# A change to a kernel

A Trainium2 kernel in raw Bass. Each change is traced through the code before it is run; then its result is given, and at the end why.

## The inputs

From the reference program:

~~~python
kernel_name = 'mk_flamingo_gated_d2_seqx_r8_421dc9'
~~~

The reference program's inputs, by name, type and shape:

~~~text
x: float32 [4, 256, 256]
ctx_1024: float32 [4, 256, 128]
mask_BxS2_bf1: bool [4, 256]
g_xattn: float32 [2]
g_ffn: float32 [2]
L0_xattn_in_proj_w: float32 [256, 128]
L0_xattn_conv_w: float32 [256, 1, 4]
L0_xattn_conv_b: float32 [256]
L0_xattn_x_proj_w: float32 [40, 256]
L0_xattn_dt_proj_w: float32 [256, 8]
L0_xattn_dt_proj_b: float32 [256]
L0_xattn_A_log: float32 [256, 16]
L0_xattn_D: float32 [256]
L0_ffn_gate_w: float32 [64, 256]
L0_ffn_wg: float32 [64, 256, 96]
L0_ffn_wu: float32 [64, 256, 96]
L0_ffn_wd: float32 [64, 96, 256]
L1_xattn_Wq: float32 [256, 2048]
L1_xattn_Wk: float32 [128, 1024]
L1_xattn_Wv: float32 [128, 1024]
L1_xattn_Wo: float32 [2048, 256]
L1_ffn_w1: float32 [1024, 256]
L1_ffn_b1: float32 [1024]
L1_ffn_ln_g: float32 [1024]
L1_ffn_ln_b: float32 [1024]
L1_ffn_w2: float32 [256, 1024]
L1_ffn_b2: float32 [256]
~~~

## The kernel

This version passes the check below. Parts that the changes do not touch are left out, as marked.

~~~python
from contextlib import ExitStack
import concourse.bass as bass
from concourse import mybir
ALU = mybir.AluOpType
ACT = mybir.ActivationFunctionType
AX = mybir.AxisListType
F32 = mybir.dt.float32
F32R = mybir.dt.float32r
BF16 = mybir.dt.bfloat16
I32 = mybir.dt.int32
U32 = mybir.dt.uint32
U8 = mybir.dt.uint8
P = 128
class Chain:
    def __init__(self, engine, sem):
        self.engine, self.sem, self.base, self.n = engine, sem, 0, 0
# ... lines 17 to 19 left out
    def wait(self, back=0):
# ... lines 21 to 24 left out
B, L, H, DM = 4, 256, 256, 128
NT = B * L // P
NS, NCONV, DTR = 16, 4, 8
DT = H // P
E, K, CAP, I = 64, 8, 64, 96
# ... lines 30 to 35 left out
GROUP = 4
RING = 4
NG = E // GROUP
# ... lines 39 to 41 left out
def build_program(nc, t, out):
    with ExitStack() as ctx:
# ... lines 44 to 48 left out
        ps = ctx.enter_context(nc.psum_tensor("ps", [P, 8, 512], F32))
        xrows = nc.dram_tensor("token_rows", (B * L + 1, ROW), F32, kind="Internal").ap()
        eout = nc.dram_tensor("expert_out", (SLOTS + 1, H), F32, kind="Internal").ap()
        ident = sb("ident", [P, P])
# ... lines 53 to 55 left out
        through = sb("through", [P, P], BF16)
# ... lines 57 to 70 left out
        idx_x = sb("idx_x", [P, NG * 2], I32)
# ... lines 72 to 86 left out
        share = ebuf[:, 6 * H:8 * H].rearrange("p (c e) -> p c e", c=NT)
# ... lines 88 to 130 left out
        mqk, nvo, folded = [], [], []
        for pair, name in ((mqk, "mqk"), (nvo, "nvo")):
# ... lines 133 to 136 left out
        mqk = [m[:].rearrange("p n (a b) -> p n a b", a=2) for m in mqk]
        with ExitStack() as high_scope:
            eo_hi = sb("eo_hi", [P, 2, 2, H], F32R, high_scope)
        w1T = sb("w1T", [P, 2, FI], BF16)
        with ExitStack() as low_scope:
            eo_lo = sb("eo_lo", [P, 2, 2, H], F32R, low_scope)
# ... lines 143 to 148 left out
        results = [xn[:, 4:6, :], xn[:, 6:8, :], pexp[:].rearrange("p (q n) e -> p q (n e)", q=2)]
# ... lines 150 to 171 left out
        slot_tok = spent[:, 1536:1536 + NG * 2]
        slot_share = spent[:, 1568:1568 + 2 * RING].rearrange("p (s q) -> p s q", s=RING)
# ... lines 174 to 182 left out
        def gate_up_slot(g):
            if g == NG - 1:
# ... lines 185 to 192 left out
        G = sb("G", [P, 2, K, H])
# ... lines 194 to 201 left out
        qT = [sb(f"qT{k}", [P, 2, L], F32R) for k in range(2)]
# ... lines 203 to 220 left out
        xnT3 = [sb(f"xnT3_{k}", [P, 2, 2, L], F32R) for k in range(2)]
# ... lines 222 to 270 left out
        d_eo = [sem(f"d_eo{k}") for k in range(3)]
# ... lines 272 to 274 left out
        wabs_ready, summed, wtern_ready = sem("wabs_ready"), sem("summed"), sem("wtern_ready")
        wternT_in_psum, wternT_ready, mask_ready = sem("wternT_in_psum"), sem("wternT_ready"), sem("mask_ready")
        xeT_in_psum, xeT_ready, gu_done = sem("xeT_in_psum"), sem("xeT_ready"), sem("gu_done")
        sg_ready, hg_ready, turned_h = sem("sg_ready"), sem("hg_ready"), sem("turned_h")
        hT_ready, down_done, eo_ready = sem("hT_ready"), sem("down_done"), sem("eo_ready")
        d_gath = [[sem(f"d_gath{cc}{half}") for half in range(2)] for cc in range(2)]
        eo_hi_ready, eo_lo_ready = sem("eo_hi_ready"), sem("eo_lo_ready")
        combined, ve3_ready, rstd3_ready = sem("combined"), sem("ve3_ready"), sem("rstd3_ready")
        xn3_ready, xnT3_in_psum, xnT3_hi, xnT3_ready = (sem("xn3_ready"), sem("xnT3_in_psum"), sem("xnT3_hi"),
                                                        sem("xnT3_ready"))
        c_hi, c_ready, rows_ready = sem("c_hi"), sem("c_ready"), sem("rows_ready")
        q_done, q_hi, q_ready = sem("q_done"), sem("q_hi"), sem("q_ready")
# ... lines 287 to 289 left out
        av_done, o_hi, o_ready, o_added = sem("av_done"), sem("o_hi"), sem("o_ready"), sem("o_added")
        x3_ready = sem("x3_ready")
        f_var = [sem("f_var0"), sem("f_var1")]
        f_root = [sem("f_root0"), sem("f_root1")]
        f_q, f_qT_in_psum, f_qT, f_h_done = sem("f_q"), sem("f_qT_in_psum"), sem("f_qT"), sem("f_h_done")
        f_h, f_silu, f_hn, f_scaled = sem("f_h"), sem("f_silu"), sem("f_hn"), sem("f_scaled")
        f_act = sem("f_act")
        f_hq, f_hqT_in_psum, f_hqT, f_y, f_out = (sem("f_hq"), sem("f_hqT_in_psum"), sem("f_hqT"), sem("f_y"),
                                                  sem("f_out"))
        f_mean = sem("f_mean")
        f_front, f_back = sem("f_front"), sem("f_back")
        f_gated, f_rest, f_last = sem("f_gated"), sem("f_rest"), sem("f_last")
        comb_steps, ln_steps = sem("comb_steps"), sem("ln_steps")
        def feeds(slot):
            return [(f, slot - NH * (f + 1)) for f in range(B - 1) if 0 <= slot - NH * (f + 1) <= 27]
        block = ctx.enter_context(nc.Block())
        def wait_count(engine, s, n):
            if not isinstance(n, int) or n > 0:
# ... lines 308 to 313 stand in the diff
        def _(sp_):
            dma = sp_.dma_start
            dma(ctx_tm[:], t["ctx_1024"].rearrange("b (c p) d -> p (b c) d", p=P)).then_inc(d_ctx, 16)
            with nc.allow_non_contiguous_dma(reason="a few hundred values"):
                dma(win[:], t["L0_xattn_in_proj_w"].rearrange("(t p) d -> p t d", p=P)).then_inc(d_win, 16)
                dma(convw[:], t["L0_xattn_conv_w"].rearrange("(t p) a k -> p t (a k)", p=P)).then_inc(d_win, 16)
                dma(xpw[:], t["L0_xattn_x_proj_w"]).then_inc(d_small, 16)
                dma(dtw[:], t["L0_xattn_dt_proj_w"].rearrange("(t p) r -> p t r", p=P)).then_inc(d_small, 16)
                dma(gw_nat[:], t["L0_ffn_gate_w"]).then_inc(d_small, 16)
                dma(convb[:], t["L0_xattn_conv_b"].rearrange("(t p) -> p t", p=P)).then_inc(d_small, 16)
                dma(dtb[:], t["L0_xattn_dt_proj_b"].rearrange("(t p) -> p t", p=P)).then_inc(d_small, 16)
                dma(dskip[:], t["L0_xattn_D"].rearrange("(t p) -> p t", p=P)).then_inc(d_small, 16)
                dma(alog[:], t["L0_xattn_A_log"].rearrange("(t p) n -> p t n", p=P)).then_inc(d_small, 16)
                dma(gates[:, 0:2], t["g_xattn"].partition_broadcast(P)).then_inc(d_small, 16)
                dma(gates[:, 2:4], t["g_ffn"].partition_broadcast(P)).then_inc(d_small, 16)
            dma(x[:], t["x"].rearrange("b (c p) h -> p (b c) h", p=P)).then_inc(d_x, 16)
            dma(mk8[:].rearrange("p b l -> p (b l)"),
                t["mask"].rearrange("b l -> (b l)").partition_broadcast(P)).then_inc(d_mask, 16)
            sp_.wait_ge(zeros_ready, 1)
            dma(xrows[B * L:B * L + 1], zeros[:]).then_inc(d_zero, 16)
            dma(eout[SLOTS:SLOTS + 1], zeros[:, 0:H]).then_inc(d_zero, 16)
            def gate_up_load(g):
                slot = gate_up_slot(g)
                if g == RING:
                    sp_.wait_ge(wqT_in_psum, NKV)
                elif RING < g < NG - 1:
                    sp_.wait_ge(gu_done, g - RING + (g > 2 * RING))
# ... lines 341 to 344 left out
            def down_load(g):
                slot = g % RING if g < NG - 1 else RING
                if RING <= g < NG - 1:
                    sp_.wait_ge(down_done, g - RING + 1)
# ... lines 349 to 353 left out
            sp_.wait_ge(d_zero, 32)
            sp_.wait_ge(dt_ready, 2)
            sp_.wait_ge(dtlow_ready, 3)
            sp_.wait_ge(mask_ready, 1)
            dma(wk, t["L1_xattn_Wk"]).then_inc(d_kv, 16)
            dma(wvv, t["L1_xattn_Wv"]).then_inc(d_kv, 16)
            for j in range(2):
                dma(wq[:, :, j, :], t["L1_xattn_Wq"][P * j:P * j + P, :].rearrange("p (g n) -> p g n", g=NKV))\
                    .then_inc(d_qo, 16)
            dma(wo[:], t["L1_xattn_Wo"].rearrange("(h p) n -> p h n", p=P)).then_inc(d_qo, 16)
            gate_up_load(NG - 1)
            down_load(NG - 1)
            for hb in range(2):
                sp_.wait_ge(xn_ready, 4 * hb + 4)
                dma(xrows[512 * hb:512 * hb + 512, 0:H].rearrange("(c p) h -> p c h", p=P),
                    xn[:, 4 * hb:4 * hb + 4, :]).then_inc(d_rows, 16)
                sp_.wait_ge(chosen_ready, 2 * hb + 2)
                dma(xrows[512 * hb:512 * hb + 512, H:].rearrange("(c p) e -> p c e", p=P),
                    share[:, 4 * hb:4 * hb + 4, :]).then_inc(d_rows, 16)
            sp_.wait_ge(mn_done, NKV)
            sp_.wait_ge(d_ffn, 48)
# ... lines 375 to 381 stand in the diff
            for g in range(NG + 2):
                if g < RING:
                    gate_up_load(g + RING + 1)
                elif RING < g < NG - 1 - RING:
                    gate_up_load(g + RING)
                if 0 <= g - 2 < NG - 1 - RING:
                    down_load(g - 2 + RING)
                if g > 1:
                    put(g - 2)
            sp_.wait_ge(down_done, NG)
            sp_.wait_ge(combined, 2)
            for dst, name in ((b1v, "L1_ffn_b1"), (lng, "L1_ffn_ln_g"), (lnb, "L1_ffn_ln_b"), (b2v, "L1_ffn_b2")):
                dma(dst, t[name].partition_broadcast(P)).then_inc(d_kv, 16)
            out_rows = out.rearrange("b (c p) h -> b p c h", p=P)
            for b in range(B):
                if b + 1 < B:
                    sp_.wait_ge(f_out, b + 1)
                    dma(out_rows[b], yb).then_inc(d_out, 16)
            for k in range(2):
                sp_.wait_ge(f_out, B + k)
                dma(out_rows[B - 1][:, k], yb[:, k]).then_inc(d_out, 16)
            sp_.wait_ge(d_out, 16 * B + 16)
            for k in range(3):
                sp_.wait_ge(d_eo[k], 16 * ((NG + 2 - k) // 3))
            sp_.wait_ge(d_zero, 32)
        @block.gpsimd
        def _(pool):
            chain = Chain(pool, pool_steps)
            nc.gpsimd.memset(ident[:], 0.0).then_inc(pool_steps, 1)
# ... lines 411 to 415 left out
            chain.link(nc.gpsimd.affine_select(out=ident[:], in_=ident[:], compare_op=ALU.not_equal, fill=1.0, base=0,
                                               pattern=[[-1, P]], channel_multiplier=1))
            nc.gpsimd.tensor_copy(identb[:], ident[:]).then_inc(consts_ready, 1)
# ... lines 419 to 444 left out
            def normal_rows(c):
                pool.wait_ge(rstd_ready, 2)
                nc.gpsimd.tensor_scalar(xn[:, c, :], x[:, c, :], mv[:, c, 0:1], rstd[:, c:c + 1],
                                        ALU.subtract, ALU.mult).then_inc(xn_ready, 1)
# ... lines 449 to 476 left out
            def take_rows(g):
                if g >= RING:
                    pool.wait_ge(hg_ready, g - RING + 1)
# ... lines 480 to 490 left out
            for g in range(RING, NG):
                take_rows(g)
            def gather(b, cc, k):
                if cc == 0 and k == 0:
# ... lines 495 to 497 left out
                col = K * (2 * b + cc) + k
                nc.gpsimd.indirect_dma_start(
                    G[:, cc, k, :], None, eout,
                    bass.IndirectOffsetOnAxis(ap=idx_g[:, col:col + 1], axis=0),
                    bounds_check=SLOTS, oob_is_err=False).then_inc(d_gath[cc][2 * k // K], 16)
# ... lines 503 to 536 left out
            for k in range(3):
                pool.wait_ge(d_eo[k], 16 * ((NG + 2 - k) // 3))
# ... lines 539 to 585 left out
        def _(act):
# ... lines 587 to 589 left out
            for k in range(2):
                act.wait_ge(ctxT_in_psum, k + 1)
                A(ctxT[:, 2 * k:2 * k + 2, PAD:], bank(k).rearrange("p (b l) -> p b l", b=2), ACT.Copy)\
                    .then_inc(ctxT_ready, 1)
            act.wait_ge(winT_in_psum, 1)
            A(winT[:, 1, 0, :], bank(4)[:, 0:P], ACT.Copy).then_inc(winT_ready, 1)
            act.wait_ge(winT_in_psum, 2)
            A(winT[:, 0], bank(5).rearrange("p (k e) -> p k e", k=NCONV), ACT.Copy).then_inc(winT_ready, 1)
            act.wait_ge(d_small, 144)
            def gate_rows(hb):
                for c in range(4 * hb, 4 * hb + 4):
                    A(sz[:, c, :], x[:, c, :], ACT.Silu, scale=rstd[:, c:c + 1], bias=nmr[:, c:c + 1])
# ... lines 602 to 612 left out
            for rows in (slice(64, 128), slice(0, 32)):
                A(split[rows, :], xdbl[rows, :], ACT.Copy).then_inc(split_high, 1)
            A(tg[:], gates[:], ACT.Tanh).then_inc(tg_ready, 1)
            A(amat[:], alog[:], ACT.Exp).then_inc(tg_ready, 1)
            for d in range(DT):
# ... lines 618 to 620 left out
                A(sp[2 * d + 1][:], sp[2 * d][:], ACT.Exp, scale=-1.0).then_inc(sp_exp, 1)
# ... lines 622 to 627 left out
            def decay(hb, m, j):
# ... lines 629 to 632 left out
                A(bank(d).rearrange("p (b l) -> p b l", b=2)[:, :, 1:],
                  dtv[:, d, 512 * hb:512 * hb + 512].rearrange("p (b l) -> p b l", b=2)[:, :, 1:],
                  ACT.Exp, scale=amat[:, d, bass.ds(2 * m + j // 2, 1)]).then_inc(da_ready, 1)
            def copy_b(hb, m, k):
                act.wait_ge(b_spread, 16 * hb + 2 * m + k + 1)
                wait_count(act, pool_dbu, 32 * hb + 2 * (2 * m + k) - 2)
                A(brow[:, k, :], bank(4), ACT.Copy).then_inc(b_copied, 1)
# ... lines 640 to 644 left out
            def rows_turned(hb, k):
                act.wait_ge(xnT_in_psum, 2 * hb + k + 1)
                A(dtv[:, k, 512 * hb:512 * hb + 512], bank(6 + k if hb else 5), ACT.Copy).then_inc(xnT_ready, 1)
# ... lines 648 to 650 left out
            def take_folded(n):
                g, k = n % NKV, 1 - n // NKV
                act.wait_ge(mn_done, n + 1)
                A((mqk, nvo)[k][0][:, 2 * g:2 * g + 2].rearrange("p a b c -> p (a b c)" if k == 0 else "p a b -> p (a b)"),
                  bank((n + 2) % 4), ACT.Copy)
                A(folded[k][:, 2 * g:2 * g + 2].rearrange("p a b -> p (a b)"), bank((n + 2) % 4), ACT.Copy)\
# ... lines 657 to 674 left out
            for n, k in enumerate((2, 3, 0, 1)):
                act.wait_ge(kvT_in_psum, n + 1)
                dst = (wkT, wvT)[k // 2]
                A(dst[:, 4 * (k % 2):4 * (k % 2) + 4, :].rearrange("p a b -> p (a b)"), bank(k), ACT.Copy)\
# ... lines 679 to 687 left out
            def turned_wq(g):
# ... lines 689 to 691 left out
                A(wqT[:, g % 2].rearrange("p a b -> p (a b)"), bank(6 + g % 2), ACT.Copy).then_inc(wqT_ready, 1)
            turned_wq(0)
            for g in range(NKV):
                if g + 1 < NKV:
                    turned_wq(g + 1)
                if g == 1:
                    act.wait_ge(idx_in_psum, 1)
                    act.wait_ge(cum_read, 2)
                    A(pos, counts, ACT.Copy).then_inc(pos_ready, 1)
# ... lines 701 to 703 left out
            def turn(g):
                act.wait_ge(xeT_in_psum, g + 1)
                wait_count(act, gu_done, g - 1)
                A(xeT[:, g % 2].rearrange("p q k c -> p (q k c)"), bank(g % 2), ACT.Copy).then_inc(xeT_ready, 1)
            def gate(g):
                act.wait_ge(gu_done, g + 1)
                wait_count(act, hg_ready, g - 1)
                A(sg[:, g % 2], bank(2 + g % 2)[:, 0:4 * I].rearrange("p (q i) -> p q i", q=2)[:, :, 0:I], ACT.Silu)\
                    .then_inc(sg_ready, 1)
            def turned_rows(g):
                act.wait_ge(turned_h, g + 1)
                wait_count(act, down_done, g - 1)
                A(hT[:, g % 2, :], ps[0:I, 6, 0:2 * P], ACT.Copy).then_inc(hT_ready, 1)
            def take_out(g):
                act.wait_ge(down_done, g + 1)
                act.wait_ge(hg_ready, g + 1)
                wait_count(act, d_eo[g % 3], 16 * (g // 3))
                wait_count(act, eo_lo_ready, g - 1)
                for q in range(2):
                    last = A(results[g % 3][:, q, :], ps[:, 4 + g % 2, H * q:H * q + H], ACT.Copy,
                             scale=slot_share[:, g % RING, q:q + 1])
                last.then_inc(eo_ready, 1)
# ... lines 726 to 731 stand in the diff
            for g in range(NG):
                if g + 2 < NG:
                    turn(g + 2)
                if g + 1 < NG:
                    gate(g + 1)
# ... lines 737 to 743 stand in the diff
                dst = w1T[:, k, :] if k < 2 else w2T[:, 4 * k - 8:4 * k - 4, :].rearrange("p a b -> p (a b)")
                A(dst, bank((k + 1) % 4).bitcast(BF16), ACT.Copy).then_inc(wternT_ready, 1)
            def context_high(b):
                wait_count(act, s_done, NH * (b - 1))
                A(cT[0][:, b % 2], ctxT[:, b, PAD:], ACT.Copy).then_inc(c_hi, 1)
            def context_rows(b):
# ... lines 750 to 762 stand in the diff
                wait_count(act, p_ready, i - 1)
                for tt in range(2):
                    last = A(pr[:, h % 2, tt, :], sneg[:, h % 2, tt, :], ACT.Exp, scale=-1.0,
                             bias=smin[:, h % 2, tt:tt + 1], accum_out=psum_[:, h % 2, tt:tt + 1])
                last.then_inc(p_exp, 1)
            def turned_p(b, h):
                i = NH * b + h
                act.wait_ge(pT_in_psum, i + 1)
                wait_count(act, av_done, i - 1)
                A(pT[:, h % 2].rearrange("p a b -> p (a b)"), bank(4), ACT.Copy).then_inc(pT_ready, 1)
            def o_high(b, h):
                i = NH * b + h
                act.wait_ge(av_done, i + 1)
                wait_count(act, o_added, i - 1)
                A(oT[0][:, h % 2], bank(3 + 2 * (h % 2))[:, 0:L], ACT.Copy).then_inc(o_hi, 1)
            def preload(at, function):
                A(spare_act[:, at:at + 1], mhalf[:, 0:1], function)
            def turned(f):
                act.wait_ge(f_qT_in_psum, f + 1)
                A(xqT, bank(2).bitcast(BF16)[:, 0:2 * H], ACT.Copy).then_inc(f_qT, 1)
            def silu(f, k):
                act.wait_ge(f_h, 2 * f + k + 1)
                wait_count(act, f_act, 6 * f)
                A(tanhs[k], hbuf[:, k, :], ACT.Tanh, scale=0.5).then_inc(f_silu, 1)
            def gelu(f, k):
                act.wait_ge(f_gated, 2 * f + k + 1)
                A(hbuf[:, k, :], hbuf[:, k, :], ACT.Gelu, scale=0.5, accum_out=fsum[:, k:k + 1]).then_inc(f_act, 1)
# ... lines 790 to 798 left out
            def turned_hidden(f, k):
                act.wait_ge(f_hqT_in_psum, 2 * f + k + 1)
                A(hqT[:, FI * k:FI * k + FI], bank(7 - 5 * k).bitcast(BF16), ACT.Copy).then_inc(f_hqT, 1)
            def tail_turned(k):
                act.wait_ge(f_qT_in_psum, B + k)
                A(xqT[:, H * k:H * k + H], bank(k).bitcast(BF16)[:, 0:H], ACT.Copy).then_inc(f_qT, 1)
            def tail_tanh(k, n):
                act.wait_ge(f_h, 2 * B - 2 + 2 * k + n + 1)
                act.wait_ge(f_act, 6 * B - 6)
                A(tanhs[k][:, 512 * n:512 * n + 512], hbuf[:, k, 512 * n:512 * n + 512], ACT.Tanh, scale=0.5)\
                    .then_inc(f_silu, 1)
            def tail_gelu(k, n):
                act.wait_ge(f_gated, 2 * B - 2 + 2 * k + n + 1)
                part = hbuf[:, k, 512 * n:512 * n + 512]
                A(part, part, ACT.Gelu, scale=0.5, accum_out=fhalf[:, k, n:n + 1]).then_inc(f_act, 1)
            def tail_deviation(k):
                act.wait_ge(f_mean, B + k)
                act.wait_ge(f_act, 6 * B - 6 + 3 * k + 2)
                A(squared, hbuf[:, k, :], ACT.Square, bias=fmean[:, k:k + 1], accum_out=fdev[:, k:k + 1])\
                    .then_inc(f_act, 1)
            def tail_squares(k):
                act.wait_ge(f_hn, 2 * B - 2 + k + 1)
                act.wait_ge(f_act, 6 * B + k)
                A(squared, hbuf[:, k, :], ACT.Square, accum_out=fsq[:, k:k + 1]).then_inc(f_act, 1)
            def tail_rounded(n):
                act.wait_ge(f_scaled, 2 * B - 2 + n + 1)
                A(hq[:, 512 * n:512 * n + 512], hbuf[:, 0, 512 * n:512 * n + 512], ACT.Copy, bias=-MAGIC)\
                    .then_inc(f_hq, 1)
            def tail_turned_hidden(n):
                act.wait_ge(f_hqT_in_psum, 2 * B - 2 + n + 1)
# ... lines 829 to 837 stand in the diff
                if 3 <= slot < NH * B + 3:
                    turned_p((slot - 3) // NH, (slot - 3) % NH)
                if b + 1 < B:
                    if h == 13:
                        context_high(b + 1)
                for f, at in feeds(slot):
                    if at == 9 and f < B - 2:
                        turned(f)
                    if at == (12 if f < B - 2 else 10):
                        silu(f, 1)
                    if at == 12 and f == B - 2:
                        gelu(f, 0)
                        gelu(f, 1)
                    if at == 18 and f < B - 2:
                        squares(f, 1)
                    if at == 22 and f < B - 2:
                        turned_hidden(f, 0)
                    if at == (22 if f < B - 2 else 20):
# ... lines 856 to 875 left out
                if b + 1 < B:
                    if h == 13:
                        norm_high(b + 1)
                    if h == 14:
                        context_rows(b + 1)
# ... lines 881 to 911 left out
        def _(pe):
            pe.wait_ge(consts_ready, 1)
            pe.wait_ge(d_ctx, 16)
            for k in range(2):
                for j in range(4):
                    last = pe.transpose(ps[:, k, P * j:P * j + P], ctx_tm[:, 4 * k + j, :], ident[:])
                last.then_inc(ctxT_in_psum, 1)
            pe.wait_ge(d_win, 32)
            pe.transpose(ps[:, 4, 0:P], win[:, 1, :], ident[:]).then_inc(winT_in_psum, 1)
            pe.wait_ge(zeros_ready, 3)
            for k in range(NCONV):
                last = pe.transpose(ps[:, 5, P * k:P * k + P], wink[:, 0, k, :], ident[:])
# ... lines 924 to 938 left out
            for d in range(DT):
                pe.transpose(ps[:, 4, n_x * d:n_x * d + n_x], xpw[:, P * d:P * d + P], ident[0:n_x, 0:n_x])
            for d in range(DT):
                pe.transpose(ps[0:DTR, 5, P * d:P * d + P], dtw[:, d, :], ident[:])
            for d in range(2):
                last = pe.transpose(ps[:, 6, E * d:E * d + E], gw_nat[:, P * d:P * d + P], ident[0:E, 0:E])
# ... lines 945 to 970 left out
            def add_pair(hb, m, k):
                if hb and isinstance(m, int) and m + k == 0:
                    pe.wait_ge(y_read, 1)
                for j in (2 * k, 2 * k + 1):
                    i = 32 * hb + 4 * m + j
                    pe.wait_ge(hc_ready, i + 1)
                    pe.matmul(bank(2 + j % 2), ident[:], hc[:, j % 2, :], start=(isinstance(m, int) and m + k == 0),
                              stop=(isinstance(m, int) and m + k == NS // 2)).then_inc(y_added, 1)
            def turn_out(hb, b):
# ... lines 980 to 986 left out
                for lt in range(2):
                    for d in range(DT):
                        last = pe.transpose(ps[:, 4 + b if hb else 5, H * lt + P * d:H * lt + P * d + P],
                                            u[:, d, 512 * hb + L * b + P * lt:512 * hb + L * b + P * lt + P], ident[:])
                last.then_inc(yT_ready, 1)
            def turn_normal(hb, k):
# ... lines 993 to 995 left out
                for c in (2 * k, 2 * k + 1):
                    pe.wait_ge(xn_ready, 4 * hb + c + 1)
                    for d in range(2):
                        last = pe.transpose(ps[:, 6 + k if hb else 5, H * (c % 2) + P * d:H * (c % 2) + P * d + P],
                                            xn[:, 4 * hb + c, P * d:P * d + P], ident[:])
# ... lines 1001 to 1044 left out
            def turn_kv(k):
                src = (wk, wvv)[k // 2]
                for j in range(4):
                    at = P * (4 * (k % 2) + j)
                    last = pe.transpose(ps[:, k, P * j:P * j + P], src[:, at:at + P], ident[:])
# ... lines 1050 to 1108 left out
            def turn_wq(g):
                if g > 1:
                    pe.wait_ge(wqT_ready, g - 1)
                for hh in range(2):
                    for j in range(2):
                        last = pe.transpose(ps[:, 6 + g % 2, L * hh + P * j:L * hh + P * j + P],
                                            wq[:, g, j, P * hh:P * hh + P], ident[:])
# ... lines 1116 to 1131 left out
            def turn_rows(g):
                pe.wait_ge(d_xe[g % RING], 32 * (g // RING + 1))
                wait_count(pe, xeT_ready, g - 1)
                for q in range(2):
                    for k in range(2):
                        last = pe.transpose(ps[:, g % 2, 2 * P * q + P * k:2 * P * q + P * k + P],
                                            xe[:, g % RING, q, k:H:2], ident[:])
                last.then_inc(xeT_in_psum, 1)
            def gate_up(g):
# ... lines 1141 to 1146 left out
                wait_count(pe, hg_ready, g - 1)
# ... lines 1148 to 1156 left out
            def turn_h(g):
                pe.wait_ge(hg_ready, g + 1)
                wait_count(pe, hT_ready, g)
                for q in range(2):
                    last = pe.transpose(ps[0:I, 6, P * q:P * q + P], hg[:, g % 2, q, :], ident[:])
                last.then_inc(turned_h, 1)
            def down(g):
                slot = g % RING if g < NG - 1 else RING
                if RING <= g < NG - 1:
                    pe.wait_ge(down_landed[slot][0], down_landed[slot][1] + 16 * (g // RING))
                pe.wait_ge(hT_ready, g + 1)
                wait_count(pe, eo_ready, g - 1)
                for q in range(2):
                    for e in range(2):
                        last = pe.matmul(ps[CAP * e:CAP * e + CAP, 4 + g % 2, H * q:H * q + H],
                                         hT[:, g % 2, P * q + CAP * e:P * q + CAP * e + CAP],
                                         down_weights(slot)[0:I, 2 * q + e, :], start=True, stop=True)
                last.then_inc(down_done, 1)
            pe.wait_ge(mn_copied, 2 * NKV)
# ... lines 1176 to 1181 stand in the diff
                                             (eo_hi, eo_lo)[n][:, g % 2, q, :], start=(g + q + tt + n == 0),
                                             stop=(g == NG - 1 and q + tt + n == 3))
                last.then_inc(summed, 1)
            def turn_ternary(k):
                if k % 2 == 0:
                    pe.wait_ge(wtern_ready, k // 2 + 1)
                src = wtern[k // 2]
                for j in range(8):
                    if k < 2:
                        part, at = src[:, H * j + P * k:H * j + P * k + P], P * j
                    else:
                        part = src[:, FI * (j % 2) + P * (4 * (k - 2) + j // 2):][:, 0:P]
                        at = H * (j // 2) + P * (j % 2)
                    last = pe.transpose(bank((k + 1) % 4).bitcast(BF16)[:, at:at + P], part, identb[:])
                last.then_inc(wternT_in_psum, 1)
            pe.wait_ge(idx_x_ready, 2)
            turn_rows(0)
            gate_up(0)
            for g in range(NG + 3):
                if g + 1 < NG:
                    turn_rows(g + 1)
                if 0 < g < NG:
                    gate_up(g)
                if g == 0:
                    pe.wait_ge(wabs_ready, 1)
                    pe.matmul(ps[:, 7, 0:2], ones[:], wabs[:], start=True, stop=True).then_inc(summed, 1)
                if 1 <= g < NG + 1:
# ... lines 1209 to 1220 stand in the diff
                return pe.matmul(o, lhs[1], rhs[0], start=False, stop=stop)
# ... lines 1222 to 1244 stand in the diff
                i = NH * b + h
                pe.wait_ge(q_ready, i + 1)
                if h == 0:
                    pe.wait_ge(c_ready, b + 1)
                wait_count(pe, s_masked, i)
                for tt in range(2):
                    last = mm3(ps[:, 1, L * tt:L * tt + L],
                               [q[:, h % 2, P * tt:P * tt + P] for q in qT], [v[:, b % 2] for v in cT], True, True)
                last.then_inc(s_done, 1)
            def turn_p(b, h):
                i = NH * b + h
                pe.wait_ge(p_ready, i + 1)
                wait_count(pe, pT_ready, i)
                for st in range(2):
                    for tt in range(2):
                        last = pe.transpose(ps[:, 4, L * st + P * tt:L * st + P * tt + P],
                                            pn[:, h % 2, tt, P * st:P * st + P], ident[:])
                last.then_inc(pT_in_psum, 1)
# ... lines 1263 to 1272 left out
            def project(b, h):
# ... lines 1274 to 1277 left out
                for tt in range(2):
                    last = mm3(ps[:, 6, H * tt:H * tt + H], [v[:, h % 2, P * tt:P * tt + P] for v in oT],
# ... lines 1280 to 1315 left out
            def tail_turn_in(k):
                pe.wait_ge(f_q, B + k)
                pe.wait_ge((q_ready, s_masked)[k], NH * B)
# ... lines 1319 to 1399 left out
        def _(dve):
# ... lines 1401 to 1410 left out
            def taps(hb, between):
                dve.wait_ge(conv_done, hb + 1)
                found = bank(2 + hb).rearrange("p (b l) -> p b l", b=2)
                total = du[:, 1, 512 * hb:512 * hb + 512].rearrange("p (b l) -> p b l", b=2)
                chain.link(V.tensor_scalar(total, found, convw[:, 1, PAD:PAD + 1], None, ALU.mult))
                between()
                for k in range(PAD - 1, 0, -1):
                    back = PAD - k
                    chain.link(V.scalar_tensor_tensor(total[:, :, back:], found[:, :, 0:L - back], convw[:, 1, k:k + 1],
                                                      total[:, :, back:], ALU.mult, ALU.add))
                V.scalar_tensor_tensor(total[:, :, PAD:], found[:, :, 0:L - PAD], convw[:, 1, 0:1],
# ... lines 1422 to 1457 left out
            chain.link(V.tensor_tensor(rest[64:128, :], xdbl[64:128, :], split[64:128, :], ALU.subtract))
            chain.link(V.tensor_copy(split[64:128, :], rest[64:128, :]))
            chain.link(V.tensor_tensor(rest[96:128, :], rest[96:128, :], split[96:128, :], ALU.subtract))
# ... lines 1461 to 1466 left out
            for d in range(DT):
                dve.wait_ge(sp_u, d + 1)
                chain.step(V.scalar_tensor_tensor(sp[2 * d + 1][:], sp[2 * d][:], -1.0, sp[2 * d + 1][:],
                                                  ALU.add, ALU.subtract))
            chain.wait()
            for d in range(DT):
                dve.wait_ge(sp_ln, d + 1)
                chain.link(V.tensor_tensor(dtv[:, d], dtv[:, d], sp[2 * d + 1][:], ALU.subtract))
# ... lines 1475 to 1524 left out
            def lower_logits(hb):
# ... lines 1526 to 1528 left out
                V.tensor_tensor(lsub[:], logits, nmax[:].unsqueeze(2).to_broadcast([P, 4, E]), ALU.subtract)\
# ... lines 1530 to 1540 left out
            def shares(hb):
# ... lines 1542 to 1544 left out
                V.tensor_tensor(share[:, half, :], pexp[:, half, :], wtop[:].unsqueeze(2).to_broadcast([P, 4, E]),
                                ALU.mult).then_inc(chosen_ready, 1)
            def cum_out(hb):
# ... lines 1548 to 1551 left out
                chain.link(V.tensor_scalar(eights, whole, 3.5, 8 * MAGIC, ALU.subtract, ALU.add))
                V.tensor_scalar(counts[:, half, :], whole, CAP + 2.0, None, ALU.min)
                V.scalar_tensor_tensor(below[:, half, :], eights, 8 * MAGIC, whole, ALU.subtract, ALU.subtract)\
# ... lines 1555 to 1565 left out
            def picks_of_slots():
                V.memset(none_b, 0.0)
                V.tensor_reduce(own_pick, ident[:].rearrange("p (b e) -> p e b", e=16), AX.X, ALU.add)
                V.tensor_reduce(pair_pick, ident[:].rearrange("p (b j e) -> p j b e", b=8, j=8), AX.XY, ALU.add)
                V.memset(owned.rearrange("p (q k) -> p q k", q=4)[:, :, 0:1], 0.0)
                chain.link(V.tensor_reduce(slot_pick.rearrange("p (e b) -> p e b", e=2),
                                           ident[:].rearrange("p (b j e) -> p e b j", b=8, j=8), AX.X, ALU.add))
                each = slot_pick.rearrange("p (e b) -> p e b", e=2)
                chain.step(V.tensor_tensor(last_pick.rearrange("p (e b) -> p e b", e=2),
                                           each[:, :, 7:8].to_broadcast([P, 2, 8]), each, ALU.subtract))
# ... lines 1576 to 1633 left out
            for c in range(4, NT):
                V.tensor_scalar(xn[:, c, :], x[:, c, :], mv[:, c, 0:1], rstd[:, c:c + 1],
                                ALU.subtract, ALU.mult).then_inc(xn_ready, 1)
# ... lines 1637 to 1673 left out
            def weight_scales():
                dve.wait_ge(summed, 1)
                chain.link(V.tensor_scalar(wmean[:], ps[:, 7, 0:2], 1.0 / (H * FI), 1e-5, ALU.mult, ALU.max))
                chain.link(V.reciprocal(wscale[:], wmean[:]))
            def ternary(k, step):
# ... lines 1679 to 1682 left out
                if step == 1:
                    chain.step(V.tensor_scalar(flat, flat, MAGIC, 1.0, ALU.subtract, ALU.min))
                if step == 2:
                    V.tensor_scalar(wtern[k], flat, -1.0, None, ALU.max).then_inc(wtern_ready, 1)
            def folded_low(k):
                dve.wait_ge(mn_copied, 2 * NKV)
                span = slice(NH // 2 * (k % 2), NH // 2 * (k % 2) + NH // 2)
                high, low = (d[:, span].rearrange("p a b c -> p (a b c)" if k < 2 else "p a b -> p (a b)")
                             for d in (mqk, nvo)[k // 2])
                full = folded[k // 2][:, span].rearrange("p a b -> p (a b)")
                V.tensor_tensor(low, full, high.bitcast(F32), ALU.subtract).then_inc(mn_low, 1)
            def gated(g):
                dve.wait_ge(sg_ready, g + 1)
                wait_count(dve, turned_h, g - 1)
                up = bank(2 + g % 2)[:, 0:4 * I].rearrange("p (q i) -> p q i", q=2)[:, :, I:2 * I]
                V.tensor_tensor(hg[:, g % 2], sg[:, g % 2], up, ALU.mult).then_inc(hg_ready, 1)
            def slot_shares(g):
                dve.wait_ge(d_xe[g % RING], 32 * (g // RING + 1))
                for e in range(2):
                    rows = slice(CAP * e, CAP * e + CAP)
                    at = 2 * ROW * (g % RING) + H + GROUP * g + e
                    chain.step(V.tensor_copy(slot_share[rows, g % RING, :], xe_flat[rows, at:at + ROW + 3:ROW + 2]))
            def placed(g):
                wait_count(dve, summed, g)
                dve.wait_ge(idx_x_ready, 2)
                for q in range(2):
# ... lines 1709 to 1714 stand in the diff
                    .then_inc(eo_lo_ready, 1)
            weight_sums()
            dve.wait_ge(d_rows, 64)
            dve.wait_ge(consts_ready, 6)
            for g in range(2):
                slot_shares(g)
                gated(g)
            for g in range(NG):
                if g + 2 < NG:
                    slot_shares(g + 2)
                if g > 0:
                    low_out(g - 1)
                if g + 2 < NG:
                    gated(g + 2)
                if g == 0:
                    weight_scales()
                    choice_ids()
                if g == 1:
                    choice_slots()
                if 2 <= g < NT:
                    slots_of(g)
                if g == NT:
                    choice_indices()
                if 7 < g < 11:
                    for n in (2 * g - 16, 2 * g - 15):
                        ternary(n // 3, n % 3)
                if 2 < g < 5:
                    folded_low(g - 3)
# ... lines 1743 to 1749 stand in the diff
                at = 8 * (b - 1) + 4 * cc
                wide, into, plus = ((2, 0, 4), (2, 2, 6), (2, 0, 2), (1, 0, 1))[k]
                for half in range(2):
                    if k < 2:
                        dve.wait_ge(d_gath[cc][half], 8 * K * b)
                if k > 1:
                    dve.wait_ge(comb_steps, at + k)
                V.tensor_tensor(G[:, cc, into:into + wide, :], G[:, cc, into:into + wide, :],
                                G[:, cc, plus:plus + wide, :], ALU.add).then_inc(comb_steps, 1)
            def add_experts(b, cc):
                c = 2 * b + cc
                if b == 0:
                    dve.wait_ge(summed, NG + 1)
                    found = ps[:, 7, H * cc:H * cc + H]
                else:
                    dve.wait_ge(comb_steps, 8 * (b - 1) + 4 * cc + 4)
                    found = G[:, cc, 0, :]
                V.scalar_tensor_tensor(x[:, c, :], found, tg[:, 2:3], x[:, c, :], ALU.mult, ALU.add)\
                    .then_inc(combined, 1)
                dve.wait_ge(combined, c + 1)
                V.bn_stats(stats[:, cc, :], x[:, c, :]).then_inc(ln_steps, 1)
                dve.wait_ge(ln_steps, 2 * c + 1)
                hold(1)
                V.bn_aggr(mv[:, cc, :], stats[:, cc, :]).then_inc(ln_steps, 1)
                if cc == 1:
                    dve.wait_ge(ln_steps, 4 * b + 4)
                    V.tensor_scalar(ve3[:], mv[:, 0:2, 1], EPS, None, ALU.add)\
                        .then_inc(ve3_ready, 1)
            def norm3(b):
                dve.wait_ge(rstd3_ready, b + 1)
# ... lines 1780 to 1786 stand in the diff
                last.then_inc(xn3_ready, 1)
            def low(dst, src, hi, s):
                V.tensor_tensor(dst, src, hi.bitcast(F32), ALU.subtract).then_inc(s, 1)
            def context_low(b):
# ... lines 1791 to 1797 stand in the diff
            def q_low(b, h):
# ... lines 1799 to 1805 stand in the diff
                wait_count(dve, p_exp, i - 1)
                hold(0)
                for tt in range(2):
                    last = V.tensor_tensor_reduce(sneg[:, h % 2, tt, :], ps[:, 1, L * tt:L * tt + L], mbias[:, b, :],
                                                  -(DH ** -0.5), 3e38, ALU.add, ALU.min,
                                                  accum_out=smin[:, h % 2, tt:tt + 1])
                last.then_inc(s_masked, 1)
            def inverse(b, h):
                i = NH * b + h
                dve.wait_ge(p_exp, i + 1)
                wait_count(dve, p_ready, i - 1)
                V.reciprocal(pinv[:, h % 2, :], psum_[:, h % 2, :]).then_inc(p_inv, 1)
            def o_low(b, h):
                i = NH * b + h
                dve.wait_ge(o_hi, i + 1)
                wait_count(dve, o_added, i - 1)
                low(oT[1][:, h % 2], bank(3 + 2 * (h % 2))[:, 0:L], oT[0][:, h % 2], o_ready)
            def add_attention(b):
# ... lines 1824 to 1869 left out
            def front_norm(f):
                step, sync = steps_of(f_front, 13, f, 4)
                for k in range(2):
                    step(V.tensor_scalar(xf[:, k, :], x[:, 2 * f + k, :], mv[:, 2 + k, 0:1], None, ALU.subtract))
                sync()
                step(V.tensor_reduce(famax[:, 0, :], xf, AX.X, ALU.max, apply_absolute_value=True))
            def front_round(f):
# ... lines 1877 to 1884 left out
                V.tensor_scalar(xq, xf.rearrange("p a h -> p (a h)"), MAGIC, None, ALU.subtract).then_inc(f_q, 1)
# ... lines 1886 to 1925 left out
            def scale_round(f, k):
# ... lines 1927 to 1930 left out
                V.tensor_scalar(hq[:, FI * k:FI * k + FI], hbuf[:, k, :], MAGIC, None, ALU.subtract)\
# ... lines 1932 to 1969 left out
            def tail_norm(k):
                step, sync = tail_steps(0)
                step(V.tensor_scalar(xf[:, k, :], x[:, 2 * B - 2 + k, :], mv[:, 2 + k, 0:1], None, ALU.subtract))
# ... lines 1973 to 1975 left out
            def tail_round(k):
# ... lines 1977 to 1983 left out
                V.tensor_scalar(xq[:, H * k:H * k + H], xf[:, k, :], MAGIC, None, ALU.subtract).then_inc(f_q, 1)
# ... lines 1985 to 2036 left out
            def tail_whole(n):
                dve.wait_ge(f_scaled, 2 * B + n + 1)
                V.tensor_scalar(hq[:, FI + 512 * n:FI + 512 * n + 512], hbuf[:, 1, 512 * n:512 * n + 512], MAGIC, None,
                                ALU.subtract).then_inc(f_last, 1)
# ... lines 2041 to 2056 left out
            for cc in range(2):
                add_experts(0, cc)
# ... lines 2059 to 2207 left out
def kernel(**inputs):
# ... lines 2209 to 2223 left out
    return r.results[0]["out_0"]
~~~

## The check

Each version is built for the chip and then run in the instruction-level simulator with its race detector on. The run must end, and the outputs must be finite and agree with the reference within bounds. A version can fail by a data race, a semaphore race, a deadlock, NaN or inf, wrong values, a read of memory that it has not written, or a refusal by the build. The simulator fills memory that was never written with NaN and refuses most reads of bytes that still belong to an earlier tile. The race detector takes semaphore waits and drains, with what follows from them, as order. Queue order serves between TensorE's matmuls and transposes, except in the row-tile case below; on another engine it does not order a compute instruction's write after an earlier compute instruction's read, whatever the distance. It also counts as data races, when nothing orders them, two engines on one PSUM bank and 32-partition quadrant, reads included; two matmuls from different row tiles of one tiling mode into one bank and quadrant; and two Pool instructions in which different Q7 cores both read or both write the same 16 partitions, the cores being counted from each operand's start partition. A wait on an engine's compute instruction covers its earlier compute instructions. Most reads of SBUF or PSUM bytes last written under another tensor's name are refused, padding included.

## Change 1, to the kernel above

~~~diff
--- before.py
+++ after.py
@@ -308,6 +308,8 @@
                 engine.wait_ge(s, n)
         def bank(k):
             return ps[:, k, :]
+        def query_out(i):
+            return ps[:, 5 if i == 1 else 0, 0:L]
         def cols(ap, a, b):
             return ap[:, a:b]
         @block.sync
@@ -375,7 +377,7 @@
             dma(w1, t["L1_ffn_w1"].rearrange("(c p) h -> p c h", p=P)).then_inc(d_ffn, 16)
             dma(w2, t["L1_ffn_w2"].rearrange("(c p) n -> p c n", p=P)).then_inc(d_ffn, 16)
             def put(g):
-                sp_.wait_ge(eo_ready, g + 1)
+                sp_.wait_ge(eo_ready, g + 1 if g < NG - 1 else NG + 1)
                 dma(eout[2 * P * g:2 * P * g + 2 * P].rearrange("(q p) h -> p q h", p=P), results[g % 3])\
                     .then_inc(d_eo[g % 3], 16)
             gate_up_load(RING)
@@ -726,6 +728,17 @@
                 act.wait_ge(eo_ready, g + 1)
                 wait_count(act, summed, g)
                 A(eo_hi[:, g % 2], results[g % 3], ACT.Copy).then_inc(eo_hi_ready, 1)
+            def take_out_last():
+                g = NG - 1
+                act.wait_ge(down_done, NG)
+                act.wait_ge(hg_ready, NG)
+                act.wait_ge(d_eo[g % 3], 16 * (g // 3))
+                act.wait_ge(eo_lo_ready, g - 1)
+                act.wait_ge(summed, g)
+                for q in range(2):
+                    found, share = ps[:, 4 + g % 2, H * q:H * q + H], slot_share[:, g % RING, q:q + 1]
+                    A(results[g % 3][:, q, :], found, ACT.Copy, scale=share).then_inc(eo_ready, 1)
+                    A(eo_hi[:, g % 2, q, :], found, ACT.Copy, scale=share).then_inc(eo_hi_ready, 1)
             turn(0)
             turn(1)
             gate(0)
@@ -737,7 +750,7 @@
                 turned_rows(g)
                 if g > 0:
                     take_out(g - 1)
-            take_out(NG - 1)
+            take_out_last()
             for k in (0, 2, 1, 3):
                 act.wait_ge(summed, NG + k % 2)
                 act.wait_ge(wternT_in_psum, k + 1)
@@ -750,13 +763,18 @@
                 wait_count(act, av_done, NH * (b - 1))
                 A(cS[:, b % 2], ctx_tm[:, 2 * b:2 * b + 2, :], ACT.Copy, scale=alive[:, b:b + 1]).then_inc(rows_ready, 1)
             def norm_high(b):
-                act.wait_ge(xnT3_in_psum, b + 1)
+                if b == 0:
+                    for j in range(2):
+                        act.wait_ge(xnT3_in_psum, j + 1)
+                        A(xnT3[0][:, 0, j, :], ps[:, 2, L * j:L * j + L], ACT.Copy).then_inc(xnT3_hi, 1)
+                    return
+                act.wait_ge(xnT3_in_psum, b + 2)
                 A(xnT3[0][:, b % 2].rearrange("p a b -> p (a b)"), bank(2), ACT.Copy).then_inc(xnT3_hi, 1)
             def q_high(b, h):
                 i = NH * b + h
                 act.wait_ge(q_done, i + 1)
                 wait_count(act, s_done, i - 1)
-                A(qT[0][:, h % 2], bank(0)[:, 0:L], ACT.Copy).then_inc(q_hi, 1)
+                A(qT[0][:, h % 2], query_out(i), ACT.Copy).then_inc(q_hi, 1)
             def exps(b, h):
                 i = NH * b + h
                 act.wait_ge(s_masked, i + 1)
@@ -829,9 +847,9 @@
                 A(hqT[:, 512 * n:512 * n + 512], bank(5 - 3 * n).bitcast(BF16)[:, 0:512], ACT.Copy).then_inc(f_hqT, 1)
             preload(0, ACT.Exp)
             context_high(0)
-            context_rows(0)
             norm_high(0)
             q_high(0, 0)
+            context_rows(0)
             q_high(0, 1)
             for slot in range(NH * B + 5):
                 b, h = divmod(slot, NH)
@@ -1176,6 +1194,8 @@
             def combine(g):
                 pe.wait_ge(eo_lo_ready, g + 1)
                 for q in range(2):
+                    if g == NG - 1 and q == 1:
+                        pe.wait_ge(eo_lo_ready, NG + 1)
                     for tt in range(2):
                         for n in range(2):
                             last = pe.matmul(ps[:, 7, H * tt:H * tt + H], place[:, g % 2, q, P * tt:P * tt + P],
@@ -1209,12 +1229,15 @@
                     turn_h(g - 1)
                 if g > NG:
                     turn_ternary(g - NG - 1)
+                if g == NG + 2:
+                    turn_ternary(2)
                 if 1 < g < NG + 2:
                     down(g - 2)
                 if g > 2:
                     combine(g - 3)
-            for k in range(2, 4):
-                turn_ternary(k)
+            turn_ternary(3)
+            for k in range(24):
+                pe.transpose(ps[:, 4 + k % 2, 0:P], ident[:], ident[:])
             def mm3(o, lhs, rhs, start, stop):
                 pe.matmul(o, lhs[0], rhs[0], start=start, stop=False)
                 pe.matmul(o, lhs[0], rhs[1], start=False, stop=False)
@@ -1222,23 +1245,27 @@
             def turn_xn3(b):
                 pe.wait_ge(xn3_ready, b + 1)
                 if b == 0:
-                    pe.wait_ge(wternT_ready, 4)
+                    pe.wait_ge(wternT_ready, 3)
                 elif b > 1:
                     pe.wait_ge(f_h, 2 * (b - 1))
                 for j in range(2):
                     for cc in range(2):
                         last = pe.transpose(ps[:, 2, L * j + P * cc:L * j + P * cc + P],
                                             xn[:, cc, P * j:P * j + P], ident[:])
-                last.then_inc(xnT3_in_psum, 1)
+                    if b == 0 or j == 1:
+                        last.then_inc(xnT3_in_psum, 1)
             def queries(b, h):
                 i = NH * b + h
-                if h == 0:
-                    pe.wait_ge(xnT3_ready, b + 1)
+                if h == 0 and b > 0:
+                    pe.wait_ge(xnT3_ready, b + 2)
                 if b == 0 and h == 0:
                     pe.wait_ge(mn_low, 4)
-                wait_count(pe, q_ready, i)
+                    pe.wait_ge(wternT_ready, 4)
+                wait_count(pe, q_ready, (0, 0, 1)[i] if i < 3 else i)
                 for j in range(2):
-                    last = mm3(ps[:, 0, 0:L], [m[:, h, j, :] for m in mqk],
+                    if i == 0:
+                        pe.wait_ge(xnT3_ready, j + 1)
+                    last = mm3(query_out(i), [m[:, h, j, :] for m in mqk],
                                [v[:, b % 2, j, :] for v in xnT3], j == 0, j == 1)
                 last.then_inc(q_done, 1)
             def scores(b, h):
@@ -1709,6 +1736,12 @@
                     col = 2 * g + q
                     chain.step(V.tensor_scalar(place[:, g % 2, q, :], iota_tok, slot_tok[:, col:col + 1], None,
                                                ALU.is_equal))
+            def low_out_last(q):
+                g = NG - 1
+                dve.wait_ge(eo_ready, NG + q)
+                dve.wait_ge(eo_hi_ready, NG + q)
+                V.tensor_tensor(eo_lo[:, g % 2, q, :], results[g % 3][:, q, :], eo_hi[:, g % 2, q, :].bitcast(F32),
+                                ALU.subtract).then_inc(eo_lo_ready, 1)
             def low_out(g):
                 dve.wait_ge(eo_hi_ready, g + 1)
                 V.tensor_tensor(eo_lo[:, g % 2], results[g % 3], eo_hi[:, g % 2].bitcast(F32), ALU.subtract)\
@@ -1743,7 +1776,8 @@
                 if 10 < g < 13:
                     folded_low(g - 9)
                 placed(g)
-            low_out(NG - 1)
+            for q in range(2):
+                low_out_last(q)
             def hold(at):
                 V.memset(spare[:, at:at + 1], 0.0)
             def add_choices(b, cc, k):
@@ -1780,7 +1814,7 @@
                 if b == 0:
                     dve.wait_ge(d_rows, 64)
                 else:
-                    dve.wait_ge(xnT3_in_psum, b)
+                    dve.wait_ge(xnT3_in_psum, b + 1)
                 for cc in range(2):
                     last = V.tensor_scalar(xn[:, cc, :], x[:, 2 * b + cc, :], mv[:, cc, 0:1], rstd3[:, cc:cc + 1],
                                            ALU.subtract, ALU.mult)
@@ -1791,7 +1825,12 @@
                 dve.wait_ge(c_hi, b + 1)
                 low(cT[1][:, b % 2], ctxT[:, b, PAD:], cT[0][:, b % 2], c_ready)
             def norm_low(b):
-                dve.wait_ge(xnT3_hi, b + 1)
+                if b == 0:
+                    for j in range(2):
+                        dve.wait_ge(xnT3_hi, j + 1)
+                        low(xnT3[1][:, 0, j, :], ps[:, 2, L * j:L * j + L], xnT3[0][:, 0, j, :], xnT3_ready)
+                    return
+                dve.wait_ge(xnT3_hi, b + 2)
                 low(xnT3[1][:, b % 2].rearrange("p a b -> p (a b)"), bank(2),
                     xnT3[0][:, b % 2].rearrange("p a b -> p (a b)"),
                     xnT3_ready)
@@ -1799,7 +1838,7 @@
                 i = NH * b + h
                 dve.wait_ge(q_hi, i + 1)
                 wait_count(dve, s_done, i - 1)
-                low(qT[1][:, h % 2], bank(0)[:, 0:L], qT[0][:, h % 2], q_ready)
+                low(qT[1][:, h % 2], query_out(i), qT[0][:, h % 2], q_ready)
             def masked(b, h):
                 i = NH * b + h
                 dve.wait_ge(s_done, i + 1)
~~~

### Trace

1. Hunks in order.
 - `query_out(i)`: query 1 goes to bank 5, all others to bank 0.
 - `put`: the last put waits for `eo_ready` NG+1 = 17.
 - `take_out_last`: ACT reads bank 5 and writes `results[0]` and `eo_hi[:,1]` per q, with two increments each on `eo_ready` and `eo_hi_ready`.
 - `norm_high`, `norm_low`, `turn_xn3`: split by j for b = 0, on bank 2. `xnT3_in_psum`, `xnT3_hi` and `xnT3_ready` shift by one.
 - `context_rows(0)` moves after `q_high(0,0)`.
 - `combine(15)` gains a wait for `eo_lo_ready` 17.
 - `turn_ternary(2)` moves ahead of `combine(15)`; 24 filler transposes go to banks 4 and 5.
 - `queries`: new waits. `low_out_last(q)`: DVE by halves. `norm3`: wait b+1. `q_low`: `query_out`.

2. Counts of the last expert group. `take_out(0..14)` gives `eo_ready` 15, then q = 0 gives 16 and q = 1 gives 17. `put(15)` waits for 17. `low_out_last(q)` waits for 16+q on both `eo_ready` and `eo_hi_ready`. `eo_lo_ready` is 15 after `low_out(14)`, then 16 and 17. `combine(15)` takes 16 for q = 0 and 17 for q = 1. All of these are met.

3. Is reuse of the buffers covered? `results[0]` was last used at g = 12: `d_eo[0]` at 16*5 = 80 covers puts 0, 3, 6, 9 and 12, and `eo_lo_ready` 14 covers `low_out(13)` and earlier. `eo_hi[:,1]` and `eo_lo[:,1]` were last read by `combine(13)`. `summed` starts with one increment from the `wabs` matmul, so `combine(13)` makes it 15, and `act.wait_ge(summed, g)` asks for 15. DVE inherits that through `eo_hi_ready`. Writing `eo_hi` straight from PSUM with the same scale rounds the same product. An ACT read of PSUM into SBUF is legal.

4. `turn_ternary(2)` writes bank 3, where `gate_up(15)` also wrote. Could `gated(15)` still be reading? `turn_h(15)` at g = 16 waits for `hg_ready` 16, which follows `sg_ready`, so both readers are finished before g = 18. Its source waits for `wtern_ready` 2. On ACT the order of copies is 0, 2, 1, 3. Copy 2 waits for `summed` 16 and `wternT_in_psum` 3, and PE reaches that without needing ACT. If `w2T` takes the space of `eo_lo` (its allocation is left out), slot 0 was last read by `combine(14)`, giving `summed` 16. No cycle appears.

5. The filler transposes write banks 4 and 5. ACT reads bank 5 in `take_out_last`. PE has passed `combine(15)`, which waited for `eo_lo_ready` 17, and that follows both ACT halves. Bank 4 was read by `take_out(14)`, which is earlier on ACT. The source `ident` is long written. The later users of these banks on PE are ordered by the queue.

6. `turn_xn3(0)` now waits for `wternT_ready` 3. With ACT order 0, 2, 1, 3, the first three copies free banks 1, 3 and 2. Bank 2 is the one it writes. Bank 0 needs the fourth copy, and `queries(0,0)` waits for 4.

7. The split of bank 2 for b = 0. PE runs:
 `for j in range(2): for cc in range(2): last = pe.transpose(ps[:, 2, L * j + P * cc: ...` and then `if b == 0 or j == 1: last.then_inc(xnT3_in_psum, 1)`.
 After j = 0 the semaphore is 1. PE then issues the two transposes of j = 1 into columns 256 to 511 of bank 2, with no wait between. ACT runs `act.wait_ge(xnT3_in_psum, 1)` and then reads `ps[:, 2, 0:L]`. Does anything hold the j = 1 transposes until that read ends, or the read until they end? The only ACT wait for them is `xnT3_in_psum` 2, and it stands after the j = 0 read. PE has no wait on `xnT3_hi` there. The bytes differ, but a bank is 2 KiB (512 fp32), so both halves lie in bank 2, on all four quadrants. The Trainium skill's PSUM page says that a TensorE write and a ScalarE access to one bank and quadrant collide even at disjoint columns, and the check counts the unordered pair as a data race.

8. The same split between ACT and DVE. `norm_low(0)` waits for `xnT3_hi` 1 and reads `ps[:, 2, 0:L]`. ACT meanwhile goes on to its j = 1 copy, which reads `ps[:, 2, L:2L]` and waits only for `xnT3_in_psum` 2. Neither waits for the other. Two readers on one bank count too. At b > 0 one full-bank copy is followed by `xnT3_hi` b+2, so that form stays ordered.

9. Remaining counts. After b = 0 `xnT3_in_psum` is 2, after b it is b+2. `norm_high(b)` waits for b+2, and `norm3(b)` for b+1, which is turn b-1. `queries(b,0)` waits for `xnT3_ready` b+2. For i = 0, j = 0 needs 1 and j = 1 needs 2. `turn_xn3(1)` reuses bank 2 after `queries(0,0)` has seen `xnT3_ready` 2. These close.

10. `query_out`: i = 0 goes to bank 0 and i = 1 to bank 5, with no `q_ready` wait for i = 1. ACT and DVE reading bank 0 do not touch bank 5. i = 2 returns to bank 0 after `q_ready` 1, and i = 3 waits for 3. The odd-head value product also uses bank 5, but its waits are left out. `scores(0,1)` needs `q_ready` 2, and probabilities of head 1 depend on that score, so the bank is read out before the product is possible. `context_rows(0)` only moves in ACT order, and `rows_ready` is not needed by `q_high(0,0)`.

11. Weighing. The values, counts and buffer reuse are consistent, and no wait cycle was found. The halves of bank 2 at b = 0 are unordered between PE writing and ACT reading, and between ACT and DVE reading. Neither pair has a closing line, so the detector can report them whatever the timing. The forecast is a data race, first on bank 2 between the j = 1 transposes and the ACT copy of j = 0.

Verdict before the run: it fails with a data race (chance of passing: 4 in 100).

### Result

The version failed with a data race.

~~~text
PsumBankConflict: PSUM bank conflict (core 0): Activation READ(ps) and the earlier PE WRITE(ps) both use PSUM bank 2, partitions 0-31, and nothing orders them: the earlier instruction is PE instruction #851 and engine Activation is only synchronized with PE instructions through #849.
Prior Instruction I-3730 :  PE Matmult out=[dt.float32@ps_set+1408:[[4096, 128], [1, 128]]] in=[dt.float32@ident_set:[[128, 128], [1, 128]], dt.float32@xn_set+384:[[2048, 128], [1, 128]]] start_tensor_calc=True stop_tensor_calc=True is_transpose=True tile_size=(128, 128) tile_position=(0, 0)  update:S[xnT3_in_psum]++1
Current Instruction I-1549 : ACT Activation wait:S[xnT3_in_psum]>=1 out=[dt.float32r@xnT3_0_set:[[1024, 128], [1, 256]]] in=[dt.float32@ps_set+1024:[[4096, 128], [1, 256]], 0, 1, 0] func=ActivationFunctionType.Copy  update:S[xnT3_hi]++1
~~~

## Trying a fix

Step 7 found this fault. Activation I-1549 reads bank 2 from offset 1024 after `xnT3_in_psum` 1; PE I-3730, #851, writes offset 1408, the j = 1 half, while the wait covers only #849. Step 8's reader pair needs the same cure: separate banks for the halves.

~~~diff
--- before.py
+++ after.py
@@ -767,5 +767,5 @@
                     for j in range(2):
                         act.wait_ge(xnT3_in_psum, j + 1)
-                        A(xnT3[0][:, 0, j, :], ps[:, 2, L * j:L * j + L], ACT.Copy).then_inc(xnT3_hi, 1)
+                        A(xnT3[0][:, 0, j, :], ps[:, 2 - j, L * j:L * j + L], ACT.Copy).then_inc(xnT3_hi, 1)
                     return
                 act.wait_ge(xnT3_in_psum, b + 2)
@@ -1251,5 +1251,5 @@
                 for j in range(2):
                     for cc in range(2):
-                        last = pe.transpose(ps[:, 2, L * j + P * cc:L * j + P * cc + P],
+                        last = pe.transpose(ps[:, 2 - j if b == 0 else 2, L * j + P * cc:L * j + P * cc + P],
                                             xn[:, cc, P * j:P * j + P], ident[:])
                     if b == 0 or j == 1:
@@ -1829,5 +1829,5 @@
                     for j in range(2):
                         dve.wait_ge(xnT3_hi, j + 1)
-                        low(xnT3[1][:, 0, j, :], ps[:, 2, L * j:L * j + L], xnT3[0][:, 0, j, :], xnT3_ready)
+                        low(xnT3[1][:, 0, j, :], ps[:, 2 - j, L * j:L * j + L], xnT3[0][:, 0, j, :], xnT3_ready)
                     return
                 dve.wait_ge(xnT3_hi, b + 2)
~~~

For b = 0 the j = 1 half moves to bank 1 on PE, ACT and DVE alike, so each bank has one writer, then ACT, then DVE, all chained by semaphores. Bank 1 is free: `wternT_ready` 3 covers the copy of `turn_ternary(0)`, and `scores(0,0)` follows `xnT3_ready` 2 on PE. Counts stay as they are. The risk left is a second fault in the rest of the change, such as bank 5 for query 1, where some waits are left out. Chance of passing: 85 in 100.

The patched version passed the check.

The run confirms that separate banks for the two halves clear the fault and that the rest of the change passes with them; the patched version was not run on a chip. The patch cures the fault: PE, ACT and DVE use the same bank for each half, and the split and its overlap are kept. It gives up only a second bank for b = 0. By the printed lines bank 3 looks free as well, since `wternT_ready` 3 also covers the copy of k = 2; the waits of the value product that later uses it are left out.

## Why change 1 failed

The deciding rule stands in the Trainium skill's PSUM page and in the message: two engines on one bank and quadrant must be ordered, whatever the columns. Before the change, one increment followed all four transposes, and ACT and then DVE each took the whole bank in one access. A chip would be harmed too if the accesses overlap: the page reports PSUM_COLLISION and wrong read data, even at disjoint columns.

The trace in hindsight. The forecast was right, and step 7 decided it. The counts hold when recounted, but step 4 is too wide in saying that PE reaches copy 2's waits "without needing ACT": `down(15)` waits for `hT_ready` 16 and `combine(14)` for `eo_lo_ready` 15, which rest on ACT work. That work stands before the copies in ACT order, so its conclusion of no cycle holds. Step 8's pair, ACT reading j = 1 while DVE reads j = 0, is not in the message, but the printed code has no wait between them; the patched version puts them in banks 1 and 2. The DVE read of j = 0 was equally unordered with PE's j = 1 writes, which the trace did not list. Step 4's placement of `w2T` and step 10's value product rest partly on left-out lines. The patched version keeps the split of the last expert group, the filler transposes and query 1 in bank 5, and the check accepts them together; none was tested alone.

To carry over. When one completion signal is split so that a reader starts on half of a PSUM tile, check whether both halves share a bank and quadrant: disjoint columns do not separate a TensorE write from another engine's read, nor two engines' reads.
